# A change to a kernel

A Trainium2 kernel in raw Bass. Each change is traced through the code before it is run; then its result is given, and at the end why.

## The inputs

From the reference program:

~~~python
kernel_name = 'mk_gnn_preln_d4_gnn_r8_9f9e7b'
~~~

The reference program's inputs, by name, type and shape:

~~~text
x: float32 [512, 512]
src: int32 [16384]
dst: int32 [16384]
L0_gnn_Wq: float32 [512, 512]
L0_gnn_bq: float32 [512]
L0_gnn_Wk: float32 [512, 512]
L0_gnn_bk: float32 [512]
L0_gnn_Wv: float32 [512, 512]
L0_gnn_bv: float32 [512]
L0_gnn_Wo: float32 [512, 512]
L0_gnn_bo: float32 [512]
L0_gnn_W1: float32 [512, 1024]
L0_gnn_b1: float32 [1024]
L0_gnn_W2: float32 [1024, 512]
L0_gnn_b2: float32 [512]
L0_gnn_g1: float32 [512]
L0_gnn_be1: float32 [512]
L0_gnn_g2: float32 [512]
L0_gnn_be2: float32 [512]
L1_gnn_wc: float32 [512, 512]
L1_gnn_wn: float32 [512, 512]
L1_gnn_bias: float32 [512]
L2_gnn_gate_W: float32 [512, 4]
L2_gnn_gate_b: float32 [4]
L2_gnn_Wl: float32 [4, 2, 512, 512]
L2_gnn_bl: float32 [4, 2, 512]
L2_gnn_Wr: float32 [4, 2, 512, 512]
L3_gnn_W: float32 [512, 512]
L3_gnn_b: float32 [512]
~~~

## The kernel

This version passes the check below. Parts that the changes do not touch are left out, as marked.

~~~python
from contextlib import ExitStack
import numpy as np
import concourse.bass as bass
from concourse import mybir
from concourse.alu_op_type import AluOpType as ALU
ACT = mybir.ActivationFunctionType
F32 = mybir.dt.float32
F32R = mybir.dt.float32r
F16 = mybir.dt.float16
BF16 = mybir.dt.bfloat16
I32 = mybir.dt.int32
AX_X = mybir.AxisListType.X
P = 128
EPS = 1e-5
TOP_K = 2
def build(nc, d, out):
    N, D = d["x"].shape
    E = d["src"].shape[0]
    NT = N // P
    DT = D // P
    FT = 2 * D // P
    CH = E // P
    HEADS = 8
    HD = D // HEADS
    PAIRS = HEADS // 2
    EXPERTS = d["L2_gnn_gate_W"].shape[1]
    SCALE = float(HD) ** -0.5
    HN = N // 2
    STEPS = 2 * NT
    HALF = N // 2
    THIRD = 172
    DIGIT = 4
    UN = 8
    UW = 4
    ACT_CHUNKS = 4
    RING = 32
    SEGMENTS = CH // RING
    FAR = 2.0 ** 100
    W_SCALE = 2.0 ** 9
    assert N == D == 512 and NT == DT == 4 and HD == 64 and CH % RING == 0 and RING % UN == 0
    at = [-(-nc.sbuf_base // 32) * 32]
    def region(size):
        start = at[0]
        at[0] += size
        return start
    def place(name, shape, dt, offset):
        return nc.alloc_sbuf_tensor_at(name, shape, dt, offset=offset)
    MAT = NT * D * 4
    rW, rX, rH, rT, rCT, rQK, rVZ, rEP, rM = (region(k * MAT) for k in (6, 1, 1, 2, 2, 4, 4, 3, 1))
# ... lines 50 to 59 left out
    T_sb = place("T_sb", [P, DT, N], F32, rT)
# ... lines 61 to 66 left out
    k_sb = place("k_sb", [P, PAIRS, N], F32, rQK + MAT)
# ... lines 68 to 75 left out
    E_BUFS = 3
# ... lines 77 to 83 left out
    z_lo = place("z_lo", [P, NT, D], F32R, rEP + 2 * MAT)
    no_edge = place("no_edge", [P, NT, N], BF16, rM)
    part = place("part", [P, NT, D], F32, rM)
    one_dst = place("one_dst", [P, RING, HALF], F16, rVZ)
    one_src = place("one_src", [P, RING, THIRD], F16, rVZ + RING * HALF * 2)
    all_dst = place("all_dst", [P, UW, N], F16, rEP)
    all_src = place("all_src", [P, UW, N], F16, rEP + UW * N * 2)
    edge_i = place("edge_i", [P, 2, CH], I32, rEP + MAT)
    edge_f = place("edge_f", [P, 2, CH], F32, rEP + MAT + 1024)
    upper = place("upper", [P, 2, CH], F32, rEP + MAT + 2048)
    edge_m = place("edge_m", [P, 2, CH], F32, rEP + MAT + 3072)
    edge_w = place("edge_w", [P, CH], F32, rEP + MAT + 4096)
    iota_n = place("iota_n", [P, N], F16, rEP + MAT + 4608)
    packed = place("packed", [P, 2, THIRD], I32, rEP + MAT + 5632)
    distance = place("distance", [P, ACT_CHUNKS, HALF], F16, rEP + 2 * MAT)
    edge_neg = place("edge_neg", [P, CH], F32, rEP + 2 * MAT + 2048)
    checked = place("checked", [P, 2], F32, rEP + MAT + 7680)
    slow_flag = place("slow_flag", [P, 1], I32, rEP + MAT + 7712)
    zeros = place("zeros", [P, N], F16, rEP)
    digits = place("digits", [P, NT, N], I32, rEP + 2 * MAT)
    row = [place(f"row{i}", [P, D], F32, rB + i * D * 4) for i in range(4)]
    row_bl = [place(f"row_bl{i}", [P, D], F32, rBL + i * D * 4) for i in range(2)]
# ... lines 106 to 108 left out
    def little(name, shape, dt=F32):
        start = small[0]
        size = int(np.prod(shape[1:])) * (2 if dt == BF16 else 4)
        small[0] += -(-size // 32) * 32
        return place(name, shape, dt, start)
    qk_bias = little("qk_bias", [P, 2, DT])
    bq, bk = qk_bias[:, 0, :], qk_bias[:, 1, :]
# ... lines 116 to 144 left out
    ident = place("ident", [P, P], F32, region(P * 4))
    m_bf = place("m_bf", [P, HN], BF16, rBL)
    neg_ident = place("neg_ident", [P, P], BF16, rBL + HN * 2)
# ... lines 148 to 151 left out
    def matrix(a, rows=slice(0, D), cols=slice(0, D)):
        return a[rows, cols].rearrange("(t p) n -> p t n", p=P)
# ... lines 154 to 157 left out
    FIRST_EXPERT = len(units)
# ... lines 159 to 163 left out
    W_LAST = len(units) - 1
# ... lines 165 to 172 left out
    def ln_no(k, t):
        return ln_order.index((k, t)) + 1
    out_order = [(k, t) for k in (LN0, LN3, LN4, LN5) for t in range(NT)]
    def ln_out_no(k, t):
        return out_order.index((k, t)) + 1
    T0, T1, T3, T4, T5 = range(5)
    C_ROWS = (2, 3, 0, 1)
    def tr_no(k, t):
        return NT * k + t + 1
    def split_no(k, t):
        return NT * (k - T1) + t + 1
    ctx = ExitStack()
    with ctx:
        ps = ctx.enter_context(nc.psum_tensor("ps", [P, 8, 512], F32))
        def sem(name):
            return ctx.enter_context(nc.semaphore(name))
        x_in = [sem(f"x_in{t}") for t in range(NT)]
        edges_in = sem("edges_in")
        cols_in = sem("cols_in")
# ... lines 192 to 198 left out
        neg_made = sem("neg_made")
        onehot = sem("onehot")
        onehot_act = sem("onehot_act")
# ... lines 202 to 209 left out
        all_used = sem("all_used")
        all_copied = sem("all_copied")
        ct_ready = sem("ct_ready")
        T_made = [sem("T_made_act"), sem("T_made_dve")]
        sums_made, rinv_made = sem("sums_made"), sem("rinv_made")
        dve = sem("dve")
        pool = sem("pool")
# ... lines 217 to 221 left out
        tr_done = sem("tr_done")
# ... lines 223 to 225 left out
        k_done, k_made = sem("k_done"), sem("k_made")
# ... lines 227 to 263 left out
        for e in range(EXPERTS):
            w_spent += [(done, 4 * (e + 1)) for done in (hid_half_done, hid_done, z_done, own_done)]
        def k_bank(j):
            return (4, 5, 6, 0)[j]
        def v_bank(t):
            return (1, 2, 3, 0)[t]
        def f32(t):
            return t.bitcast(F32)
        SLOT_BANK = (4, 6, 2)
        def slot_bank(i, g):
            return SLOT_BANK[(2 * i + g) % 3]
        def score_of(i, h):
            half = h // 2 % 2
            return ps[:, slot_bank(i, h // 4) + h % 2, half * HN:(half + 1) * HN]
        def group_scores(i, g):
            bank = slot_bank(i, g)
            return ps[:, bank:bank + 2, :].rearrange("p b (w n) -> p w b n", w=2)
        def wo_bank(t):
            return (6, 7, 4, 5)[t]
        def attended():
            return ps[:, 0:2, :].rearrange("p b (w n) -> p (b w) n", w=2)
        def probabilities(engine, i, heads):
            e = e_bufs[i % E_BUFS][:, heads]
            return engine.tensor_tensor(e, e, rsum[:, i % 2:i % 2 + 1, :].to_broadcast(list(e.shape)), ALU.mult)
# ... lines 288 to 294 left out
            def load_row(i):
                name, slot = rows_in[i]
                if i in row_free:
                    sp.wait_ge(*row_free[i])
                sp.dma_start(row[slot][:], d[name].unsqueeze(0).to_broadcast([P, D])).then_inc(row_in[slot], 16)
            def load_bl(e):
                if e >= 2:
                    sp.wait_ge(own_made, NT * (e - 1))
                sp.dma_start(row_bl[e % 2][:], d["L2_gnn_bl"][e, 1].unsqueeze(0).to_broadcast([P, D]))\
                  .then_inc(bl_in[e % 2], 16)
            def load_columns():
                with nc.allow_non_contiguous_dma("small per-partition vectors"):
                    for dst, src in ((bq, d["L0_gnn_bq"].rearrange("(j p) -> p j", p=P)),
                                     (bk, d["L0_gnn_bk"].rearrange("(j p) -> p j", p=P)),
                                     (b1[:], d["L0_gnn_b1"].rearrange("(j p) -> p j", p=P)),
                                     (gate_w[:], d["L2_gnn_gate_W"].rearrange("(t p) e -> p t e", p=P)),
                                     (gate_b[:], d["L2_gnn_gate_b"].unsqueeze(0).to_broadcast([P, EXPERTS]))):
                        sp.dma_start(dst, src).then_inc(cols_in, 16)
                    for e in range(EXPERTS):
                        sp.dma_start(bl0[:, e, :], d["L2_gnn_bl"][e, 0].rearrange("(j p) -> p j", p=P))\
                           .then_inc(cols_in, 16)
# ... lines 316 to 337 left out
        def _(gp):
# ... lines 339 to 348 left out
            def split_lo(u):
                gp.wait_ge(hi_made, u + 1)
                gp.wait_ge(*(w_spent[u - 2] if u >= 2 else (wo_done, NT)))
                s = u % 2
                gp.tensor_tensor(w_lo[s][:, 0:2], stage[s][:, 0:2], f32(w_hi[s][:, 0:2]), ALU.subtract)
                gp.tensor_tensor(w_lo[s][:, 2:4], stage[s][:, 2:4], f32(w_hi[s][:, 2:4]), ALU.subtract)\
                  .then_inc(lo_made, 1)
            def split_lo_tile(u, k):
                if k == 0:
                    gp.wait_ge(hi_made, u + 1)
                s = u % 2
                ins = gp.tensor_tensor(w_lo[s][:, k], stage[s][:, k], f32(w_hi[s][:, k]), ALU.subtract)
                if k == DT - 1:
                    ins.then_inc(lo_made, 1)
            def rstd_of(k):
                for t in range(NT):
                    power(ln_no(k, t))
            def power(n):
                gp.wait_ge(ln_var, n)
                gp.tensor_tensor(rstd[:, n - 1:n], vareps[:, n - 1:n], half_neg, ALU.pow).then_inc(ln_rstd, 1)
            def add_row(i, t, target, done):
                slot = rows_in[i][1]
                if t == 0:
                    gp.wait_ge(row_in[slot], 16 * (1 + sum(s == slot for _, s in rows_in[:i])))
                ins = gp.tensor_tensor(target[:, t, :], target[:, t, :], row[slot][:], ALU.add)
                ins.then_inc(done, 1)
# ... lines 375 to 382 left out
            for t in range(NT):
                gp.wait_ge(tr_done, tr_no(T1, t))
                add_row(B2, t, h_sb, b2_added)
            gp.memset(ones[:], 1.0).then_inc(ones_made, 1)
# ... lines 387 to 398 left out
            gp.wait_ge(pow_ask, 1)
            gp.tensor_tensor(isd[:], isd[:], half_neg.to_broadcast([P, NT]), ALU.pow).then_inc(pow_made, 1)
            split_lo(FIRST_EXPERT)
            rstd_of(LN4)
# ... lines 403 to 406 left out
        def _(act):
            def split_hi(u):
                act.wait_ge(stage_in[u % 2], 16 * (u // 2 + 1))
                act.wait_ge(*(w_spent[u - 2] if u >= 2 else ((q_done, DT), (k_done, DT))[u]))
                nc.scalar.activation(w_hi[u % 2][:], stage[u % 2][:], ACT.Copy).then_inc(hi_made, 1)
            def normalise(k, t, dst, src, func):
                n = ln_no(k, t)
                act.wait_ge(ln_scale, ln_out_no(k, t))
                nc.scalar.activation(dst[:, t, :], src[:, t, :], func, scale=rstd[:, n - 1:n],
                                     bias=shift[:, n - 1:n]).then_inc(ln_out, 1)
            def transposed_hi(k, bank, only=None):
                for t in range(NT) if only is None else [only]:
                    act.wait_ge(tr_done, tr_no(k, t))
                    place_of = wo_bank(t) if k == T1 else bank + t
                    nc.scalar.activation(T_hi[:, :, t * P:(t + 1) * P],
                                         ps[:, place_of, :].rearrange("p (k n) -> p k n", k=DT),
                                         ACT.Copy).then_inc(tr_hi, 1)
            act.dma_start(edge_i[:, 0, :], d["src"].rearrange("(p c) -> p c", p=P)).then_inc(edges_in, 16)
            act.dma_start(edge_i[:, 1, :], d["dst"].rearrange("(p c) -> p c", p=P)).then_inc(edges_in, 16)
            for t in range(NT):
                normalise(LN0, t, h_sb, x_sb, ACT.Relu)
            def packed_one_hots(first, count):
                with act.Fori(0, count // UN) as g:
                    turn = g + first // UN
                    if first >= RING:
                        act.wait_ge(onehot_used, g + (first - RING) // UN + 1)
                    act.wait_ge(onehot_act, turn + 1)
                    for s in range(ACT_CHUNKS):
                        c = g * UN + (first + UN - ACT_CHUNKS + s)
                        last = nc.scalar.activation(distance[:, s, :], iota_n[:, 0:HALF], ACT.Abs,
                                                    bias=edge_neg[:, bass.ds(c, 1)])
                    last.then_inc(distance_made, 1)
                    act.wait_ge(distance_made, turn + 1)
                    slot = g * UN + (first % RING + UN - ACT_CHUNKS)
                    nc.scalar.activation(one_dst[:, bass.ds(slot, ACT_CHUNKS), :], distance[:], ACT.Relu, scale=-1.0,
                                         bias=one_col).then_inc(onehot_act, 1)
            for t in (0, 2):
                act.wait_ge(tr_done, tr_no(T0, t))
                nc.scalar.activation(T_sb[:, :, t * P:(t + 1) * P], ps[:, t, :].rearrange("p (k n) -> p k n", k=DT),
                                     ACT.Copy).then_inc(T_made[0], 1)
            act.wait_ge(consts, 4)
            packed_one_hots(0, RING)
            act.wait_ge(cols_in, 16 * (5 + EXPERTS))
            packed_one_hots(RING, RING)
            for j in range(PAIRS):
                act.wait_ge(q_done, j + 1)
                nc.scalar.activation(q_sb[:, j, :], ps[:, j, :], ACT.Identity, bias=bq[:, j:j + 1])\
                  .then_inc(q_made, 1)
            packed_one_hots(2 * RING, RING)
            packed_one_hots(3 * RING, RING)
            split_hi(W1A)
            act.wait_ge(digits_made, 1)
            nc.scalar.activation(ct_hi[:], digits[:], ACT.Copy).then_inc(ct_hi_made, 1)
            def exponentials(i):
                for g in range(2):
                    if i >= E_BUFS:
                        act.wait_ge(pv_done, 2 * (i - E_BUFS) + g + 1)
                    act.wait_ge(centred, 2 * i + g + 1)
                    heads = e_bufs[i % E_BUFS][:, g * HEADS // 2:(g + 1) * HEADS // 2]
                    nc.scalar.activation(heads.rearrange("p (w b) n -> p w b n", w=2), group_scores(i, g), ACT.Exp,
                                         scale=SCALE).then_inc(exp_done, 1)
            def attended_out(half):
                act.wait_ge(pv_done, 2 * NT * (half + 1))
                nc.scalar.activation(att_sb[:, :, half * HN:(half + 1) * HN], attended(), ACT.Copy)\
                  .then_inc(att_made, 1)
            def coarse_scores(i, g):
                act.wait_ge(score_done, 2 * i + g + 1)
                if i >= 1:
                    act.wait_ge(max_read, i)
                heads = s_bf[:, g * HEADS // 2:(g + 1) * HEADS // 2]
                nc.scalar.activation(heads.rearrange("p (w b) n -> p w b n", w=2), group_scores(i, g), ACT.Copy)\
                  .then_inc(coarse_made, 1)
# ... lines 479 to 492 left out
            for n, s in enumerate(C_ROWS):
                act.wait_ge(c_tr, n + 1)
                nc.scalar.activation(c_hi[:, s, :], ps[:, s, :], ACT.Copy).then_inc(c_hi_made, 1)
            for t in range(NT // 2, NT):
                transposed_hi(T1, None, t)
# ... lines 498 to 511 left out
            for t in range(NT):
                act.wait_ge(beta_done, t + 1)
                nc.scalar.activation(R_hi[:, t, :], ps[:, t, :], ACT.Copy).then_inc(beta_hi_made, 1)
            split_hi(FIRST_EXPERT)
            split_hi(FIRST_EXPERT + 1)
            act.wait_ge(gamma_done, NT)
            for t in range(NT):
                normalise(LN4, t, h_sb, x_sb, ACT.Relu)
                act.wait_ge(ln_out, ln_out_no(LN4, t))
                nc.scalar.activation(R_hi[:, t, :], h_sb[:, t, :], ACT.Copy).then_inc(hr_hi_made, 1)
                if t >= 1:
                    transposed_hi(T4, 0, t - 1)
            transposed_hi(T4, 0, NT - 1)
            for j in range(DT):
                act.wait_ge(agg_sum, j + 1)
                nc.scalar.activation(agg_hi[:, j, :], tmp[:, j, :], ACT.Copy).then_inc(agg_hi_made, 1)
            act.wait_ge(gexp_ask, 1)
            nc.scalar.activation(gate[:], logit[:], ACT.Exp).then_inc(gexp_done, 1)
            for e in range(EXPERTS):
# ... lines 531 to 537 left out
                for t in range(NT):
                    act.wait_ge(z_done, NT * e + t + 1)
                    nc.scalar.activation(z_hi[:, t, :], ps[:, 4 + t, :], ACT.Copy).then_inc(z_hi_made, 1)
                split_hi(u + 4)
                for t in range(NT):
# ... lines 543 to 550 left out
            for t in range(NT):
                act.wait_ge(H_made, t + 1)
                nc.scalar.activation(R_hi[:, t, :], tmp[:, t, :], ACT.Copy).then_inc(H_hi_made, 1)
            for t in range(NT):
                act.wait_ge(last_sum, t + 1)
# ... lines 556 to 558 left out
        def _(v):
            order = [0]
            def link(ins):
                order[0] += 1
                ins.then_inc(dve, 1)
                v.wait_ge(dve, order[0])
            def norm_stats(k, t, src):
                n = ln_no(k, t)
                link(nc.vector.bn_stats(stats[:], src[:, t, :]))
                link(nc.vector.bn_aggr(moments[:, n - 1, :], stats[:]))
                nc.vector.tensor_scalar(vareps[:, n - 1:n], moments[:, n - 1, 1:2], EPS, None, ALU.add)\
                  .then_inc(ln_var, 1)
            def norm_shift(k, t):
                n = ln_no(k, t)
                v.wait_ge(ln_rstd, n)
                nc.vector.scalar_tensor_tensor(shift[:, n - 1:n], moments[:, n - 1, 0:1], -1.0, rstd[:, n - 1:n],
                                               ALU.mult, ALU.mult).then_inc(ln_scale, 1)
            def norm_scaled(k, t, gain, goal, base):
                n = ln_no(k, t)
                link(nc.vector.scalar_tensor_tensor(h_sb[:, t, :], h_sb[:, t, :], moments[:, n - 1, 0:1], gain[:],
                                                    ALU.subtract, ALU.mult))
                v.wait_ge(ln_rstd, n)
                return nc.vector.scalar_tensor_tensor(goal, h_sb[:, t, :], rstd[:, n - 1:n], base, ALU.mult, ALU.add)
            def wait_row(i):
                slot = rows_in[i][1]
                v.wait_ge(row_in[slot], 16 * (1 + sum(s == slot for _, s in rows_in[:i])))
                return row[slot]
            def transposed_lo(k, bank, t):
                v.wait_ge(tr_hi, split_no(k, t))
                cols = slice(t * P, (t + 1) * P)
                place_of = wo_bank(t) if k == T1 else bank + t
                nc.vector.tensor_tensor(T_lo[:, :, cols], ps[:, place_of, :].rearrange("p (k n) -> p k n", k=DT),
                                        f32(T_hi[:, :, cols]), ALU.subtract).then_inc(tr_lo, 1)
# ... lines 592 to 595 left out
                    norm_shift(LN0, t - 1)
            norm_shift(LN0, NT - 1)
            v.wait_ge(edges_in, 32)
            link(nc.vector.tensor_copy(edge_f[:], edge_i[:]))
            link(nc.vector.tensor_scalar(upper[:, 1, :], edge_f[:, 1, :], float(HALF), None, ALU.is_ge))
            link(nc.vector.tensor_scalar(upper[:, 0, :], edge_f[:, 0, :], float(THIRD), None, ALU.is_ge))
            link(nc.vector.scalar_tensor_tensor(upper[:, 0, :], edge_f[:, 0, :], float(2 * THIRD), upper[:, 0, :],
                                                ALU.is_ge, ALU.add))
            link(nc.vector.scalar_tensor_tensor(edge_m[:, 0, :], upper[:, 0, :], -float(THIRD), edge_f[:, 0, :],
                                                ALU.mult, ALU.add))
            link(nc.vector.scalar_tensor_tensor(edge_m[:, 1, :], upper[:, 1, :], -float(HALF), edge_f[:, 1, :],
                                                ALU.mult, ALU.add))
            base = 4.0 ** DIGIT
            link(nc.vector.tensor_scalar(edge_w[:], upper[:, 0, :], (base - 1) ** 2 / 2, (base - 1) * (3 - base) / 2,
                                         ALU.mult, ALU.add))
            link(nc.vector.tensor_tensor(edge_w[:], edge_w[:], upper[:, 0, :], ALU.mult))
            link(nc.vector.tensor_scalar(upper[:, 1, :], upper[:, 1, :], (2.0 ** DIGIT - 1) / W_SCALE, 1 / W_SCALE,
                                         ALU.mult, ALU.add))
            link(nc.vector.scalar_tensor_tensor(edge_w[:], edge_w[:], 1.0, upper[:, 1, :], ALU.add, ALU.mult))
            nc.vector.tensor_scalar(edge_neg[:], edge_m[:, 1, :], -1.0, None, ALU.mult).then_inc(onehot_act, 1)
            v.wait_ge(consts, 4)
            nc.vector.tensor_scalar(neg_ident[:], ident[:], -1.0, None, ALU.mult).then_inc(neg_made, 1)
            def packed_one_hots(first, count):
                with v.Fori(0, count // UN) as g:
                    if first >= RING:
                        v.wait_ge(onehot_used, g + (first - RING) // UN + 1)
                    for s in range(UN):
                        c = g * UN + (first + s)
                        slot = g * UN + (first % RING + s)
                        if s < UN - ACT_CHUNKS:
                            nc.vector.tensor_scalar(one_dst[:, bass.ds(slot, 1), :].squeeze(1), iota_n[:, 0:HALF],
                                                    edge_m[:, 1, bass.ds(c, 1)], None, ALU.is_equal)
                        last = nc.vector.tensor_scalar(one_src[:, bass.ds(slot, 1), :].squeeze(1), iota_n[:, 0:THIRD],
                                                       edge_m[:, 0, bass.ds(c, 1)], edge_w[:, bass.ds(c, 1)],
                                                       ALU.is_equal, ALU.mult)
                    last.then_inc(onehot, 1)
            for t in (1, 3):
                v.wait_ge(tr_done, tr_no(T0, t))
                nc.vector.tensor_copy(T_sb[:, :, t * P:(t + 1) * P], ps[:, t, :].rearrange("p (k n) -> p k n", k=DT))\
                  .then_inc(T_made[1], 1)
            packed_one_hots(0, RING)
            packed_one_hots(RING, RING)
            packed_one_hots(2 * RING, RING)
            packed_one_hots(3 * RING, RING)
            v.wait_ge(cols_in, 16 * (5 + EXPERTS))
            for j in range(PAIRS):
                v.wait_ge(k_done, j + 1)
                nc.vector.tensor_scalar(k_sb[:, j, :], ps[:, k_bank(j), :], bk[:, j:j + 1], None, ALU.add)\
                  .then_inc(k_made, 1)
            v.wait_ge(onehot_used, CH // UN)
            counted = ps[:, 7, 0:2 * THIRD]
            link(nc.vector.tensor_scalar(packed[:], counted.rearrange("p (m n) -> p m n", m=2), W_SCALE, 2.0 ** 24,
                                         ALU.mult, ALU.min))
            for src_up in range(3):
                width = min(THIRD, N - src_up * THIRD)
                for dst_up in range(2):
                    shift_by = DIGIT * (dst_up + 2 * src_up)
                    last = nc.vector.tensor_scalar(
                        digits[:, 2 * dst_up:2 * dst_up + 2, src_up * THIRD:src_up * THIRD + width],
                        packed[:, :, 0:width], shift_by,
                        2 ** DIGIT - 1 if shift_by < 5 * DIGIT else 2 ** 24 - 1, ALU.logical_shift_right,
                        ALU.bitwise_and)
            last.then_inc(digits_made, 1)
            v.wait_ge(digits_made, 1)
            link(nc.vector.tensor_reduce(in_deg[:], digits[:], AX_X, ALU.add))
# ... lines 661 to 663 left out
                                         ALU.mult))
            nc.vector.tensor_tensor(checked[:, 0:1], checked[:, 0:1], checked[:, 1:2], ALU.add).then_inc(total_ask, 1)
            nc.vector.tensor_scalar(no_edge[:], digits[:], 0.0, FAR, ALU.is_equal, ALU.mult)
            v.wait_ge(total_done, 1)
            nc.vector.tensor_scalar(slow_flag[0:1, :], ps[0:1, 7, 0:1], float(E), None, ALU.not_equal)\
              .then_inc(flag_made, 1)
            v.wait_ge(flag_made, 1)
            slow = v.value_load(slow_flag[0:1, 0:1], min_val=0, max_val=1)
            v.wait_ge(ct_hi_made, 1)
            with v.If(slow > 0):
                def whole_one_hots(s, c):
                    nc.vector.tensor_scalar(all_dst[:, s, :], iota_n[:], edge_f[:, 1, bass.ds(c, 1)], None,
                                            ALU.is_equal)
                    nc.vector.tensor_scalar(all_src[:, s, :], iota_n[:], edge_f[:, 0, bass.ds(c, 1)], None,
                                            ALU.is_equal).then_inc(all_onehot, 1)
                for s in range(UW):
                    whole_one_hots(s, s)
                with v.Fori(1, CH // UW) as g:
                    for s in range(UW):
                        v.wait_ge(all_used, g * UW + (s + 1 - UW))
                        whole_one_hots(s, g * UW + s)
                v.wait_ge(all_used, CH)
                nc.vector.tensor_copy(ct_hi[:], ps[:, 4:8, :]).then_inc(all_copied, 1)
                v.wait_ge(all_copied, 1)
# ... lines 688 to 695 left out
            def values_in(t):
                v.wait_ge(v_done, t + 1)
                nc.vector.tensor_tensor(v_sb[:, t, :], ps[:, v_bank(t), :], bv_row[:], ALU.add).then_inc(v_made, 1)
            for t in range(NT - 1):
                values_in(t)
            def maxima(i):
                v.wait_ge(coarse_made, 2 * (i + 1))
                if i >= 1:
                    v.wait_ge(max_done, i)
                nc.vector.tensor_tensor(s_max[:], s_bf[:, 0:4], s_bf[:, 4:8], ALU.max).then_inc(max_read, 1)
                v.wait_ge(max_read, i + 1)
                link(nc.vector.tensor_tensor(s_max[:, 0:2], s_max[:, 0:2], s_max[:, 2:4], ALU.max))
                if i >= 1:
                    v.wait_ge(centred, 2 * i)
                nc.vector.tensor_tensor(m_bf[:], s_max[:, 0], s_max[:, 1], ALU.max).then_inc(max_done, 1)
# ... lines 711 to 727 left out
            def h1_start(t):
                v.wait_ge(wo_done, t + 1)
                v.wait_ge(bo_added, t + 1)
                link(nc.vector.tensor_tensor(h_sb[:, t, :], ps[:, wo_bank(t), :], h_sb[:, t, :], ALU.add))
                norm_stats(LN1, t, h_sb)
            def h1_finish(t):
                norm_scaled(LN1, t, g1_row, h_sb[:, t, :], be1_row[:]).then_inc(h_ready, 1)
# ... lines 735 to 779 left out
            def x1_finish(t):
                v.wait_ge(be2_added, t + 1)
                link(norm_scaled(LN2, t, g2_row, x_sb[:, t, :], x_sb[:, t, :]))
                norm_stats(LN3, t, x_sb)
# ... lines 784 to 815 left out
            def row_lo(t):
                v.wait_ge(hr_hi_made, t + 1)
                nc.vector.tensor_tensor(R_lo[:, t, :], h_sb[:, t, :], f32(R_hi[:, t, :]), ALU.subtract)\
                  .then_inc(hr_lo_made, 1)
# ... lines 820 to 839 left out
            def over_experts(a):
                return a[:].unsqueeze(2).to_broadcast([P, NT, EXPERTS])
# ... lines 842 to 861 left out
            for e in range(EXPERTS):
# ... lines 863 to 884 left out
                for t in range(NT):
                    v.wait_ge(near_done, NT * e + t + 1)
                    v.wait_ge(own_gated, NT * e + t + 1)
                    nc.vector.scalar_tensor_tensor(part[:, t, :], ps[:, 4 + t, :], inv_gate[:, t:t + 1],
                                                   part[:, t, :], ALU.mult, ALU.add).then_inc(expert_sum, 1)
                    if e == EXPERTS - 1 and t >= 1:
                        norm_shift(LN5, t - 1)
# ... lines 892 to 913 left out
            def finish(t):
                v.wait_ge(last_relu, t + 1)
                nc.vector.scalar_tensor_tensor(x_sb[:, t, :], tmp[:, t, :], no_edge_nan[:, t:t + 1], x_sb[:, t, :],
                                               ALU.add, ALU.add).then_inc(x4_made, 1)
# ... lines 918 to 924 left out
        def _(pe):
            def mm3(goal, a_hi, a_lo, b_hi, b_lo, start, stop, **kw):
                nc.tensor.matmul(goal, a_hi, b_hi, start=start, stop=False, **kw)
                nc.tensor.matmul(goal, a_hi, b_lo, start=False, stop=False, **kw)
                return nc.tensor.matmul(goal, a_lo, b_hi, start=False, stop=stop, **kw)
            def weights(u):
                pe.wait_ge(lo_made, u + 1)
                return w_hi[u % 2], w_lo[u % 2]
            def col(t):
                return slice(t * P, (t + 1) * P)
            def transposes(bank, t):
                for j in range(DT):
                    last = nc.tensor.transpose(ps[:, bank, col(j)], h_sb[:, t, col(j)], ident[:])
                last.then_inc(tr_done, 1)
            def rows_tile(bank, t, w, done):
                for k in range(DT):
                    last = mm3(ps[:, bank, :], T_hi[:, k, col(t)], T_lo[:, k, col(t)], w[0][:, k, :],
                               w[1][:, k, :], k == 0, k == DT - 1)
                last.then_inc(done, 1)
            def sums_over_edges(bank, counts_hi, counts_lo, r_hi, r_lo, ready, value, together, done):
                def products(k, t):
                    goal = ps[:, bank + t, :]
                    nc.tensor.matmul(goal, counts_hi[:, k, col(t)], r_hi[:, k, :], start=k == 0, stop=False)
                    return nc.tensor.matmul(goal, counts_hi[:, k, col(t)], r_lo[:, k, :], start=False,
                                            stop=k == NT - 1)
                for k in range(together):
                    pe.wait_ge(ready, value + k + 1)
                    for t in range(NT):
                        products(k, t)
                    if k == 0:
                        with pe.If(slow > 0):
                            pe.wait_ge(ready, value + NT)
                            for t in range(NT):
                                for kk in range(NT):
                                    nc.tensor.matmul(ps[:, bank + t, :], counts_lo[:, kk, col(t)], r_hi[:, kk, :],
                                                     start=False, stop=False, skip_group_check=True)
                pe.wait_ge(ready, value + NT)
                for t in range(NT):
                    for k in range(together, NT):
                        last = products(k, t)
                    last.then_inc(done, 1)
            def count_groups(first, count):
                for g in range(first, first + count):
                    pe.wait_ge(onehot, g + 1)
                    pe.wait_ge(onehot_act, g + 2)
                    for s in range(g * UN % RING, g * UN % RING + UN):
                        for m in range(2):
                            last = nc.tensor.matmul(ps[:, 7, m * THIRD:(m + 1) * THIRD],
                                                    one_dst[:, s, m * P:(m + 1) * P], one_src[:, s, :],
                                                    start=False, stop=False, skip_group_check=True)
                    last.then_inc(onehot_used, 1)
            def plain_rows_tile(bank, t, src, w, done):
                for k in range(DT):
                    last = nc.tensor.matmul(ps[:, bank, :], src[:, k, col(t)], w[:, k, :], start=k == 0,
                                            stop=k == DT - 1)
                last.then_inc(done, 1)
            def plain_columns_tile(bank, j, w, done):
                for k in range(DT):
                    last = nc.tensor.matmul(ps[:, bank, :], w[:, k, col(j)], T_sb[:, k, :], start=k == 0,
                                            stop=k == DT - 1)
                last.then_inc(done, 1)
# ... lines 986 to 988 left out
                transposes(t, t)
            pe.wait_ge(zero_made, 1)
            nc.tensor.matmul(ps[:, 7, :], zeros[:, 0:P], zeros[:], start=True, stop=False, skip_group_check=True)
            pe.wait_ge(T_made[0], 2)
            pe.wait_ge(T_made[1], 2)
            pe.wait_ge(raw_in["q"], 16)
            groups = 0
            for j, ready in enumerate((0, 1, 2, 2)):
                plain_columns_tile(j, j, w_q, q_done)
                count_groups(groups, ready)
                groups += ready
            pe.wait_ge(raw_in["k"], 16)
            for j, ready in enumerate((3, 3, 3, 2)):
                if k_bank(j) == 0:
                    pe.wait_ge(q_made, 1)
                plain_columns_tile(k_bank(j), j, w_k, k_done)
                count_groups(groups, ready)
                groups += ready
            pe.wait_ge(q_made, PAIRS)
            pe.wait_ge(k_made, PAIRS)
            pe.wait_ge(raw_in["v"], 16)
            plain_rows_tile(v_bank(0), 0, T_sb, w_v, v_done)
            plain_rows_tile(v_bank(1), 1, T_sb, w_v, v_done)
            pe.wait_ge(total_ask, 1)
            nc.tensor.matmul(ps[0:1, 7, 0:1], checked[:, 0:1], one_col, start=True, stop=True).then_inc(total_done, 1)
            plain_rows_tile(v_bank(2), 2, T_sb, w_v, v_done)
            pe.wait_ge(flag_made, 1)
            slow = pe.value_load(slow_flag[0:1, 0:1], min_val=0, max_val=1)
            with pe.If(slow > 0):
                def count(slot, value, start):
                    pe.wait_ge(all_onehot, value)
                    for t in range(NT):
                        last = nc.tensor.matmul(ps[:, 4 + t, :], all_dst[:, slot, col(t)], all_src[:, slot, :],
                                                start=start, stop=False, skip_group_check=True)
                    last.then_inc(all_used, 1)
# ... lines 1024 to 1029 left out
            def twice(a):
                return a.unsqueeze(1).to_broadcast([P, 2, HN])
            def scores(i, g):
                mt, half, n = i % NT, i // NT, 2 * i + g
                if n == 0:
                    pe.wait_ge(neg_made, 1)
                    pe.wait_ge(ct_ready, 1)
                elif n == 2:
# ... lines 1038 to 1049 left out
            def centre(i, g):
                pe.wait_ge(max_done, i + 1)
                for b in range(2):
                    last = nc.tensor.matmul(ps[:, slot_bank(i, g) + b, :], neg_ident[:], twice(m_bf[:]), start=False,
                                            stop=True, skip_group_check=True)
                last.then_inc(centred, 1)
            def values(i, part_no):
                mt = i % NT
                if i == 0:
                    pe.wait_ge(v_made, NT)
                if i == NT:
                    pe.wait_ge(att_made, 1)
                pe.wait_ge(prob_done, 2 * i + part_no + 1)
                for h in range(4 * part_no, 4 * part_no + 4):
                    rows = slice(HD * (h % 2), HD * (h % 2 + 1))
# ... lines 1065 to 1091 left out
            def count_transposes(src, bank, s, done):
                for t in range(NT):
                    last = nc.tensor.transpose(ps[:, bank, col(t)], f32(src[:, t, col(s)]), ident[:])
                last.then_inc(done, 1)
# ... lines 1096 to 1238 left out
_INS = ["x", "src", "dst",
# ... lines 1240 to 1243 left out
def kernel(**inputs):
# ... lines 1245 to 1248 left out
    for name in _INS:
        a = np.ascontiguousarray(inputs[name])
        arrays[f"in_{name}"] = a
        d[name] = nc.dram_tensor(f"in_{name}", a.shape, mybir.dt.from_np(a.dtype), kind="ExternalInput").ap()
    out = nc.dram_tensor("out", arrays["in_x"].shape, F32, kind="ExternalOutput").ap()
# ... lines 1254 to 1257 left out
~~~

## The check

Each version is built for the chip and then run in the instruction-level simulator with its race detector on. The run must end, and the outputs must be finite and agree with the reference within bounds. A version can fail by a data race, a semaphore race, a deadlock, NaN or inf, wrong values, a read of memory that it has not written, or a refusal by the build. The simulator fills memory that was never written with NaN and refuses most reads of bytes that still belong to an earlier tile.

## Change 1, to the kernel above

~~~diff
--- before.py
+++ after.py
@@ -28,15 +28,15 @@
     HN = N // 2
     STEPS = 2 * NT
     HALF = N // 2
-    THIRD = 172
-    DIGIT = 4
+    DIGIT = 3
+    ONE = 127 - 9
     UN = 8
     UW = 4
     ACT_CHUNKS = 4
     RING = 32
     SEGMENTS = CH // RING
     FAR = 2.0 ** 100
-    W_SCALE = 2.0 ** 9
+    W_SCALE = 2.0 ** (127 - ONE)
     assert N == D == 512 and NT == DT == 4 and HD == 64 and CH % RING == 0 and RING % UN == 0
     at = [-(-nc.sbuf_base // 32) * 32]
     def region(size):
@@ -84,21 +84,23 @@
     z_lo = place("z_lo", [P, NT, D], F32R, rEP + 2 * MAT)
     no_edge = place("no_edge", [P, NT, N], BF16, rM)
     part = place("part", [P, NT, D], F32, rM)
-    one_dst = place("one_dst", [P, RING, HALF], F16, rVZ)
-    one_src = place("one_src", [P, RING, THIRD], F16, rVZ + RING * HALF * 2)
+    one_dst = place("one_dst", [P, RING, P], F16, rVZ)
+    one_src = place("one_src", [P, RING, HALF], F16, rVZ + RING * P * 2)
     all_dst = place("all_dst", [P, UW, N], F16, rEP)
     all_src = place("all_src", [P, UW, N], F16, rEP + UW * N * 2)
     edge_i = place("edge_i", [P, 2, CH], I32, rEP + MAT)
     edge_f = place("edge_f", [P, 2, CH], F32, rEP + MAT + 1024)
-    upper = place("upper", [P, 2, CH], F32, rEP + MAT + 2048)
+    part_no = place("part_no", [P, 2, CH], I32, rEP + MAT + 1024)
+    inner = place("inner", [P, 2, CH], I32, rEP + MAT + 2048)
     edge_m = place("edge_m", [P, 2, CH], F32, rEP + MAT + 3072)
+    edge_bits = place("edge_bits", [P, CH], I32, rEP + MAT + 4096)
     edge_w = place("edge_w", [P, CH], F32, rEP + MAT + 4096)
     iota_n = place("iota_n", [P, N], F16, rEP + MAT + 4608)
-    packed = place("packed", [P, 2, THIRD], I32, rEP + MAT + 5632)
-    distance = place("distance", [P, ACT_CHUNKS, HALF], F16, rEP + 2 * MAT)
-    edge_neg = place("edge_neg", [P, CH], F32, rEP + 2 * MAT + 2048)
+    packed = place("packed", [P, HALF], I32, rEP + MAT + 5632)
+    inner_dst = place("inner_dst", [P, CH], F16, rEP + MAT + 6656)
     checked = place("checked", [P, 2], F32, rEP + MAT + 7680)
     slow_flag = place("slow_flag", [P, 1], I32, rEP + MAT + 7712)
+    distance = place("distance", [P, ACT_CHUNKS, P], F16, rEP + 2 * MAT)
     zeros = place("zeros", [P, N], F16, rEP)
     digits = place("digits", [P, NT, N], I32, rEP + 2 * MAT)
     row = [place(f"row{i}", [P, D], F32, rB + i * D * 4) for i in range(4)]
@@ -210,7 +212,8 @@
         all_used = sem("all_used")
         all_copied = sem("all_copied")
         ct_ready = sem("ct_ready")
-        T_made = [sem("T_made_act"), sem("T_made_dve")]
+        T_made = sem("T_made")
+        edges_whole = sem("edges_whole")
         sums_made, rinv_made = sem("sums_made"), sem("rinv_made")
         dve = sem("dve")
         pool = sem("pool")
@@ -433,17 +436,17 @@
                     act.wait_ge(onehot_act, turn + 1)
                     for s in range(ACT_CHUNKS):
                         c = g * UN + (first + UN - ACT_CHUNKS + s)
-                        last = nc.scalar.activation(distance[:, s, :], iota_n[:, 0:HALF], ACT.Abs,
-                                                    bias=edge_neg[:, bass.ds(c, 1)])
+                        last = nc.scalar.activation(distance[:, s, :], iota_n[:, 0:P], ACT.Abs, scale=-1.0,
+                                                    bias=edge_m[:, 1, bass.ds(c, 1)])
                     last.then_inc(distance_made, 1)
                     act.wait_ge(distance_made, turn + 1)
                     slot = g * UN + (first % RING + UN - ACT_CHUNKS)
                     nc.scalar.activation(one_dst[:, bass.ds(slot, ACT_CHUNKS), :], distance[:], ACT.Relu, scale=-1.0,
                                          bias=one_col).then_inc(onehot_act, 1)
-            for t in (0, 2):
+            for t in range(NT):
                 act.wait_ge(tr_done, tr_no(T0, t))
                 nc.scalar.activation(T_sb[:, :, t * P:(t + 1) * P], ps[:, t, :].rearrange("p (k n) -> p k n", k=DT),
-                                     ACT.Copy).then_inc(T_made[0], 1)
+                                     ACT.Copy).then_inc(T_made, 1)
             act.wait_ge(consts, 4)
             packed_one_hots(0, RING)
             act.wait_ge(cols_in, 16 * (5 + EXPERTS))
@@ -454,6 +457,10 @@
                   .then_inc(q_made, 1)
             packed_one_hots(2 * RING, RING)
             packed_one_hots(3 * RING, RING)
+            for j in range(PAIRS):
+                act.wait_ge(k_done, j + 1)
+                nc.scalar.activation(k_sb[:, j, :], ps[:, k_bank(j), :], ACT.Identity, bias=bk[:, j:j + 1])\
+                  .then_inc(k_made, 1)
             split_hi(W1A)
             act.wait_ge(digits_made, 1)
             nc.scalar.activation(ct_hi[:], digits[:], ACT.Copy).then_inc(ct_hi_made, 1)
@@ -596,65 +603,46 @@
                     norm_shift(LN0, t - 1)
             norm_shift(LN0, NT - 1)
             v.wait_ge(edges_in, 32)
-            link(nc.vector.tensor_copy(edge_f[:], edge_i[:]))
-            link(nc.vector.tensor_scalar(upper[:, 1, :], edge_f[:, 1, :], float(HALF), None, ALU.is_ge))
-            link(nc.vector.tensor_scalar(upper[:, 0, :], edge_f[:, 0, :], float(THIRD), None, ALU.is_ge))
-            link(nc.vector.scalar_tensor_tensor(upper[:, 0, :], edge_f[:, 0, :], float(2 * THIRD), upper[:, 0, :],
-                                                ALU.is_ge, ALU.add))
-            link(nc.vector.scalar_tensor_tensor(edge_m[:, 0, :], upper[:, 0, :], -float(THIRD), edge_f[:, 0, :],
+            link(nc.vector.tensor_scalar(inner[:, 0, :], edge_i[:, 0, :], HALF - 1, None, ALU.bitwise_and))
+            link(nc.vector.tensor_scalar(inner[:, 1, :], edge_i[:, 1, :], P - 1, None, ALU.bitwise_and))
+            nc.vector.tensor_copy(edge_m[:], inner[:]).then_inc(onehot_act, 1)
+            link(nc.vector.tensor_copy(inner_dst[:], inner[:, 1, :]))
+            link(nc.vector.tensor_scalar(part_no[:, 0, :], edge_i[:, 0, :], 8, None, ALU.logical_shift_right))
+            link(nc.vector.tensor_scalar(part_no[:, 1, :], edge_i[:, 1, :], 7, None, ALU.logical_shift_right))
+            link(nc.vector.tensor_scalar(part_no[:, 1, :], part_no[:, 1, :], DIGIT, ONE, ALU.mult, ALU.add))
+            link(nc.vector.scalar_tensor_tensor(edge_bits[:], part_no[:, 0, :], NT * DIGIT, part_no[:, 1, :],
                                                 ALU.mult, ALU.add))
-            link(nc.vector.scalar_tensor_tensor(edge_m[:, 1, :], upper[:, 1, :], -float(HALF), edge_f[:, 1, :],
-                                                ALU.mult, ALU.add))
-            base = 4.0 ** DIGIT
-            link(nc.vector.tensor_scalar(edge_w[:], upper[:, 0, :], (base - 1) ** 2 / 2, (base - 1) * (3 - base) / 2,
-                                         ALU.mult, ALU.add))
-            link(nc.vector.tensor_tensor(edge_w[:], edge_w[:], upper[:, 0, :], ALU.mult))
-            link(nc.vector.tensor_scalar(upper[:, 1, :], upper[:, 1, :], (2.0 ** DIGIT - 1) / W_SCALE, 1 / W_SCALE,
-                                         ALU.mult, ALU.add))
-            link(nc.vector.scalar_tensor_tensor(edge_w[:], edge_w[:], 1.0, upper[:, 1, :], ALU.add, ALU.mult))
-            nc.vector.tensor_scalar(edge_neg[:], edge_m[:, 1, :], -1.0, None, ALU.mult).then_inc(onehot_act, 1)
+            link(nc.vector.tensor_scalar(edge_bits[:], edge_bits[:], 23, None, ALU.logical_shift_left))
+            v.wait_ge(onehot_act, 1)
             v.wait_ge(consts, 4)
-            nc.vector.tensor_scalar(neg_ident[:], ident[:], -1.0, None, ALU.mult).then_inc(neg_made, 1)
             def packed_one_hots(first, count):
                 with v.Fori(0, count // UN) as g:
                     if first >= RING:
                         v.wait_ge(onehot_used, g + (first - RING) // UN + 1)
+                    own = UN - ACT_CHUNKS
+                    chunks, slots = bass.ds(g * UN + first, own), bass.ds(g * UN + first % RING, own)
+                    nc.vector.tensor_tensor(one_dst[:, slots, :],
+                                            iota_n[:, 0:P].unsqueeze(1).to_broadcast([P, own, P]),
+                                            inner_dst[:, chunks].unsqueeze(2).to_broadcast([P, own, P]), ALU.is_equal)
                     for s in range(UN):
                         c = g * UN + (first + s)
                         slot = g * UN + (first % RING + s)
-                        if s < UN - ACT_CHUNKS:
-                            nc.vector.tensor_scalar(one_dst[:, bass.ds(slot, 1), :].squeeze(1), iota_n[:, 0:HALF],
-                                                    edge_m[:, 1, bass.ds(c, 1)], None, ALU.is_equal)
-                        last = nc.vector.tensor_scalar(one_src[:, bass.ds(slot, 1), :].squeeze(1), iota_n[:, 0:THIRD],
+                        last = nc.vector.tensor_scalar(one_src[:, bass.ds(slot, 1), :].squeeze(1), iota_n[:, 0:HALF],
                                                        edge_m[:, 0, bass.ds(c, 1)], edge_w[:, bass.ds(c, 1)],
                                                        ALU.is_equal, ALU.mult)
                     last.then_inc(onehot, 1)
-            for t in (1, 3):
-                v.wait_ge(tr_done, tr_no(T0, t))
-                nc.vector.tensor_copy(T_sb[:, :, t * P:(t + 1) * P], ps[:, t, :].rearrange("p (k n) -> p k n", k=DT))\
-                  .then_inc(T_made[1], 1)
             packed_one_hots(0, RING)
             packed_one_hots(RING, RING)
             packed_one_hots(2 * RING, RING)
             packed_one_hots(3 * RING, RING)
-            v.wait_ge(cols_in, 16 * (5 + EXPERTS))
-            for j in range(PAIRS):
-                v.wait_ge(k_done, j + 1)
-                nc.vector.tensor_scalar(k_sb[:, j, :], ps[:, k_bank(j), :], bk[:, j:j + 1], None, ALU.add)\
-                  .then_inc(k_made, 1)
             v.wait_ge(onehot_used, CH // UN)
-            counted = ps[:, 7, 0:2 * THIRD]
-            link(nc.vector.tensor_scalar(packed[:], counted.rearrange("p (m n) -> p m n", m=2), W_SCALE, 2.0 ** 24,
-                                         ALU.mult, ALU.min))
-            for src_up in range(3):
-                width = min(THIRD, N - src_up * THIRD)
-                for dst_up in range(2):
-                    shift_by = DIGIT * (dst_up + 2 * src_up)
-                    last = nc.vector.tensor_scalar(
-                        digits[:, 2 * dst_up:2 * dst_up + 2, src_up * THIRD:src_up * THIRD + width],
-                        packed[:, :, 0:width], shift_by,
-                        2 ** DIGIT - 1 if shift_by < 5 * DIGIT else 2 ** 24 - 1, ALU.logical_shift_right,
-                        ALU.bitwise_and)
+            counted = ps[:, 7, 0:HALF]
+            link(nc.vector.tensor_scalar(packed[:], counted, W_SCALE, 2.0 ** 24, ALU.mult, ALU.min))
+            for digit in range(2 * NT):
+                half, quarter = digit // NT, digit % NT
+                last = nc.vector.tensor_scalar(digits[:, quarter, half * HALF:(half + 1) * HALF], packed[:],
+                                               DIGIT * digit, 2 ** DIGIT - 1 if digit < 2 * NT - 1 else 2 ** 24 - 1,
+                                               ALU.logical_shift_right, ALU.bitwise_and)
             last.then_inc(digits_made, 1)
             v.wait_ge(digits_made, 1)
             link(nc.vector.tensor_reduce(in_deg[:], digits[:], AX_X, ALU.add))
@@ -664,6 +652,7 @@
                                          ALU.mult))
             nc.vector.tensor_tensor(checked[:, 0:1], checked[:, 0:1], checked[:, 1:2], ALU.add).then_inc(total_ask, 1)
             nc.vector.tensor_scalar(no_edge[:], digits[:], 0.0, FAR, ALU.is_equal, ALU.mult)
+            nc.vector.tensor_scalar(neg_ident[:], ident[:], -1.0, None, ALU.mult).then_inc(neg_made, 1)
             v.wait_ge(total_done, 1)
             nc.vector.tensor_scalar(slow_flag[0:1, :], ps[0:1, 7, 0:1], float(E), None, ALU.not_equal)\
               .then_inc(flag_made, 1)
@@ -676,6 +665,8 @@
                                             ALU.is_equal)
                     nc.vector.tensor_scalar(all_src[:, s, :], iota_n[:], edge_f[:, 0, bass.ds(c, 1)], None,
                                             ALU.is_equal).then_inc(all_onehot, 1)
+                nc.vector.tensor_copy(edge_f[:], edge_i[:]).then_inc(edges_whole, 1)
+                v.wait_ge(edges_whole, 1)
                 for s in range(UW):
                     whole_one_hots(s, s)
                 with v.Fori(1, CH // UW) as g:
@@ -968,10 +959,8 @@
                     pe.wait_ge(onehot, g + 1)
                     pe.wait_ge(onehot_act, g + 2)
                     for s in range(g * UN % RING, g * UN % RING + UN):
-                        for m in range(2):
-                            last = nc.tensor.matmul(ps[:, 7, m * THIRD:(m + 1) * THIRD],
-                                                    one_dst[:, s, m * P:(m + 1) * P], one_src[:, s, :],
-                                                    start=False, stop=False, skip_group_check=True)
+                        last = nc.tensor.matmul(ps[:, 7, 0:HALF], one_dst[:, s, :], one_src[:, s, :],
+                                                start=False, stop=False, skip_group_check=True)
                     last.then_inc(onehot_used, 1)
             def plain_rows_tile(bank, t, src, w, done):
                 for k in range(DT):
@@ -989,23 +978,21 @@
                 transposes(t, t)
             pe.wait_ge(zero_made, 1)
             nc.tensor.matmul(ps[:, 7, :], zeros[:, 0:P], zeros[:], start=True, stop=False, skip_group_check=True)
-            pe.wait_ge(T_made[0], 2)
-            pe.wait_ge(T_made[1], 2)
+            pe.wait_ge(T_made, NT)
             pe.wait_ge(raw_in["q"], 16)
             groups = 0
-            for j, ready in enumerate((0, 1, 2, 2)):
+            for j, ready in enumerate((1, 1, 2, 2)):
                 plain_columns_tile(j, j, w_q, q_done)
                 count_groups(groups, ready)
                 groups += ready
             pe.wait_ge(raw_in["k"], 16)
-            for j, ready in enumerate((3, 3, 3, 2)):
+            for j, ready in enumerate((2, 2, 3, 3)):
                 if k_bank(j) == 0:
                     pe.wait_ge(q_made, 1)
                 plain_columns_tile(k_bank(j), j, w_k, k_done)
                 count_groups(groups, ready)
                 groups += ready
             pe.wait_ge(q_made, PAIRS)
-            pe.wait_ge(k_made, PAIRS)
             pe.wait_ge(raw_in["v"], 16)
             plain_rows_tile(v_bank(0), 0, T_sb, w_v, v_done)
             plain_rows_tile(v_bank(1), 1, T_sb, w_v, v_done)
@@ -1014,6 +1001,7 @@
             plain_rows_tile(v_bank(2), 2, T_sb, w_v, v_done)
             pe.wait_ge(flag_made, 1)
             slow = pe.value_load(slow_flag[0:1, 0:1], min_val=0, max_val=1)
+            pe.wait_ge(k_made, PAIRS)
             with pe.If(slow > 0):
                 def count(slot, value, start):
                     pe.wait_ge(all_onehot, value)
~~~

### Trace

1. Hunks in order.
 - Constants: THIRD is dropped, DIGIT becomes 3, ONE is 118, and W_SCALE is still 2^9.
 - Buffers: `one_dst` is [P,32,128] and `one_src` [P,32,256]. New are `part_no`, `inner`, `edge_bits`, `inner_dst`. `packed` is [P,256], `distance` is [P,4,128], and `upper` and `edge_neg` are gone.
 - Semaphores: `T_made` becomes one semaphore; `edges_whole` is new.
 - ACT: distance uses scale -1 with bias `edge_m`; ACT copies all four T_sb tiles and now writes `k_sb`.
 - DVE: integer preparation of edges, one broadcast `tensor_tensor` per group, and eight digits. The T_sb copies, the k_sb writes and the `cols_in` wait leave. `neg_ident` is made later, and `edge_f` only inside the If.
 - PE: one count matmul per chunk, new group splits, and the `k_made` wait moves down.

2. Space. Four calls of `packed_one_hots` with 32 chunks give CH = 128, matching 16 groups of 8. From rEP+MAT:
 - edge_i 0-1024, edge_f/part_no 1024-2048, inner 2048-3072, edge_m 3072-4096;
 - edge_bits/edge_w 4096-4608, iota_n 4608-5632, packed 5632-6656, inner_dst 6656-6912;
 - checked at 7680.

 Among these tensors the only overlaps are the two named pairs. In rVZ the ring takes 8192 + 16384 = 24576 bytes, below the former 27392 and within 32768. `distance` takes 1024 bytes under `digits`. The first digits write follows `v.wait_ge(onehot_used, CH // UN)`. PE gave that sixteenth count after `pe.wait_ge(onehot_act, g + 2)` reached 17, so the last Relu read of `distance` is finished.

3. Are the weights right? `part_no[:,0]` = src>>8 (0 or 1) and `part_no[:,1]` = 3*(dst>>7)+118. `edge_bits` = 12*half + 3*quarter + 118, from 118 to 139. 139<<23 is about 1.17e9, below 2^31. As fp32 bits this is 2^(e-127): 2^-9 up to 2^12, exact in F16. Shifts and masks never share an instruction with mult or add. The Trainium skill's page on DVE scalar operands gives raw bits for logical shifts and exact fp32 arithmetic below 2^24, which covers the small sums.

4. Is `edge_w` read without a writer? It is never written under its own name. The bytes at +4096 are written by `link(nc.vector.tensor_scalar(edge_bits[:], edge_bits[:], 23, ...))` at the same offset, 512 bytes in full, before any read. Both names are fixed-offset raw placements of equal extent, so physically the bytes are initialised. A refusal would need ownership tracked by name, which no printed line shows. This stays the least certain access.

5. Preparation order on DVE. `inner` is complete through two `link`s. The `edge_m` copy increments `onehot_act`, and later `v.wait_ge(onehot_act, 1)` precedes its use. Could an ACT increment meet that wait instead? ACT's first Relu comes after its own `act.wait_ge(onehot_act, turn + 1)` with turn 0, so increment 1 can only be the DVE copy. `inner_dst`, `part_no` and `edge_bits` are each linked. ACT's bias reads `edge_m` after the same increment.

6. One-hots. Group g = 0, first = 0: DVE writes slots 0-3 from [P,4,128] broadcasts of iota_n and inner_dst, both F16 in SBUF; ACT writes slots 4-7. Group 5 (first 32, g 1) uses slots 8-15 after `onehot_used` ≥ 2. Group 15 uses slots 24-31 after 12. ACT's value is relu(1-|m-iota|), which is 1 only at equality. `distance` is rewritten only after the prior Relu's increment. `last` is still the final `one_src` instruction, behind the `one_dst` instruction on DVE's strict FIFO.

7. Count and decode. lhsT is [128,128] and rhs [128,256], into bank 7 columns 0-255. The zero matmul with start=True covers 0-511, so start=False accumulates onto zeros. Decode shift 3*(4*half+quarter) matches the weights, and `digits[:, quarter, half*256:...]` has dst tile = dst>>7 and partition = dst&127, the layout the old `2*dst_up+m` gave. Eight digits of 3 bits fill 24 bits. A cell reaching 8 carries one unit upward and lowers the total; clamping at 2^24 also lowers it, except for a top digit of exactly 8 above zeros, which decodes as 8. So `not_equal` to E selects the slow path. Lines forming `checked` are partly left out.

8. Slow path. `edge_i` is never overwritten by the preparation, since the buffers that the preparation writes start at rEP+MAT + 1024 or above. `edge_f` is copied and awaited through `edges_whole` before `whole_one_hots`. Its alias `part_no` has had its last linked read.

9. Progress of PE and ACT. The q phase counts 1+1+2+2 = 6 groups and the k phase 2+2+3+3 = 10, total 16. ACT produces groups 0-3 freely; groups 4-7 need used 1-4, which the q phase supplies. ACT then evacuates q with all q_done present. Groups 8-11 need used 5-8: PE reaches 6 in the q phase and 8 after k tile 0. Group 12 needs 9, supplied after k tile 1, whose counts are groups 8 and 9. k tile 3 needs `q_made` 1, already issued before group 8. After group 15 ACT writes k with all k_done reachable. No cycle appears.

10. Banks after the moved `k_made` wait. k occupies 4,5,6,0. v tiles 0,1,2 go to 1,2,3, freed by `q_made` 4. The total matmul goes to bank 7, and its operand chain runs from DVE's linked read of the counts. Slow counting uses banks 4-7, after `pe.wait_ge(k_made, PAIRS)`. v tile 3 (bank 0) is not among the printed earlier tiles, so it lies in left-out lines beyond. ACT reading 4,5,6,0 meets neither PE in 1-3 nor DVE in 7; DVE's `values_in` 0-2 reads banks 1-3.

11. Removed waits. DVE lost `cols_in`. ACT waits it before group 4, then increments `onehot_act`, PE waits that, and DVE waits `onehot_used` 16, so later DVE reads of columns stay ordered. DVE's `tr_done` waits are covered by the same PE chain. ACT's own `bk` read follows its `cols_in` wait. PE waits `T_made` 4, where four ACT copies increment, before using banks 0-3 and T_sb.

12. `neg_ident` is now written after `no_edge`, but PE still waits `neg_made` at n == 0 before centring. `ident` is guarded by `consts`. The DVE instruction needs nothing from PE's scores, so no cycle arises. The parameter `part_no` of `values` hides the new tensor harmlessly.

13. Weighing. No certain or possible fault was found in the printed lines. The riskiest new access is the F32 read of `edge_w` over bytes written as `edge_bits`, closed by the linked shift-left at the same offset. Smaller doubts are Python-int immediates in mult/add and left-out users of removed names. The forecast is that the version should pass.

Verdict before the run: it passes the check (chance of passing: 82 in 100).

### Result

The version read memory that it had not written, or went out of bounds.

~~~text
RuntimeError: Attempt to read data for sbuf tensor edge_w_99 (id: 56) accessed memory that's potentially conflicting with
  - edge_bits_98 (line 47, 
~~~

## Trying a fix

Step 4 found this place and left it open. The message refuses a read of `edge_w_99` (id: 56) because it may conflict with `edge_bits_98`; "line 47" belongs to the latter, is the allocation inside `place`, and the text is cut there. A repair must make the last write of these 512 bytes under the name that is read.

~~~diff
--- before.py
+++ after.py
@@ -613,5 +613,5 @@
             link(nc.vector.scalar_tensor_tensor(edge_bits[:], part_no[:, 0, :], NT * DIGIT, part_no[:, 1, :],
                                                 ALU.mult, ALU.add))
-            link(nc.vector.tensor_scalar(edge_bits[:], edge_bits[:], 23, None, ALU.logical_shift_left))
+            link(nc.vector.tensor_scalar(edge_w[:].bitcast(I32), edge_bits[:], 23, None, ALU.logical_shift_left))
             v.wait_ge(onehot_act, 1)
             v.wait_ge(consts, 4)
~~~

The shift now writes all of `edge_w` through an int32 view, so its later float reads meet bytes written under their own name and the same bit patterns. Input and output still cover exactly the same elements, and `link` still orders the write before use. No count or space total changes. The risks are the overlap of two names inside one instruction and a later fault in decoding or bank use that the early stop hid. Chance of passing: 83 in 100.

The patched version passed the check.

The pass confirms that ownership by name was the obstacle: once the last write goes through a view of `edge_w`, the float reads are accepted. The patch only quiets the check, since the bytes, values and order are those of the failing version, and a chip would do the same with both (the patched version was not run on one). It gives up nothing of the change. The similar pair `part_no` and `edge_f` needs no mending.

## Why change 1 failed

The deciding rule comes from the stated check, which refuses most reads of bytes that still belong to an earlier tile; the run shows that an equal offset and size do not lift it. In the earlier kernel these lines were protected because `edge_w` was both written and read under its own name.

By the code, a chip would not be harmed by this fault: same offset, same size, and `link` makes DVE wait for each write before the read (not run on a chip).

The trace in hindsight. Step 4 found the exact access and weighed it wrongly. It said "Both names are fixed-offset raw placements of equal extent, so physically the bytes are initialised" and "A refusal would need ownership tracked by name, which no printed line shows."

The first of these sentences is true of the bytes but does not answer the check. The second led the forecast astray, because the check's own text pointed to that rule: the simulator "refuses most reads of bytes that still belong to an earlier tile". The missing write of `edge_w` was noted, and physical equality was put in place of the rule. The kernel's own `f32(t)`, which returns `t.bitcast(F32)`, showed how this code views one tensor under another type.

Step 13 repeated the error by closing the riskiest access with the linked shift, which orders the bytes but does not change their owner.

The other counts hold on recounting: 8192 + 16384 = 24576 bytes, exponents 118 to 139, and groups 6 + 10 = 16. The `edge_f`/`part_no` overlap in step 8 also stands in the patched version, where `edge_f` is written under its own name before it is read.

To carry over. When a change reinterprets bits through a second tensor placed over the same bytes, check that the name being read is also the name that was last written. Ordering the write before the read does not meet this simulator's ownership rule, while a write through a `bitcast` view of the tensor that is read does.
